# A change to a kernel

A Trainium2 kernel in raw Bass. Each change is traced through the code before it is run; then its result is given, and at the end why.

## The inputs

From the reference program:

~~~python
kernel_name = 'mk_xattn_ffn_d4_seqx_r8_f9d2dc'
~~~

The reference program's inputs, by name, type and shape:

~~~text
x: float32 [16, 128, 256]
ctx_2048: float32 [16, 128, 256]
fside_S2_0: float32 [128]
mask_SxS2_bc0: bool [128, 128]
mask_BxS2_bk0: bool [16, 128]
L0_xattn_Wq: float32 [256, 256]
L0_xattn_bq: float32 [256]
L0_xattn_Wk: float32 [64, 256]
L0_xattn_bk: float32 [64]
L0_xattn_Wv: float32 [64, 256]
L0_xattn_bv: float32 [64]
L0_xattn_Wo: float32 [256, 256]
L0_xattn_bo: float32 [256]
L0_ffn_w_gate: float32 [1024, 256]
L0_ffn_w_up: float32 [1024, 256]
L0_ffn_w_down: float32 [256, 1024]
L1_xattn_k: float32 [16, 256]
L1_ffn_w_norm: float32 [256]
L1_ffn_w_router: float32 [256, 32]
L1_ffn_w_gate: float32 [32, 256, 176]
L1_ffn_w_up: float32 [32, 256, 176]
L1_ffn_w_down: float32 [32, 176, 256]
L1_ffn_sw_gate: float32 [256, 704]
L1_ffn_sw_up: float32 [256, 704]
L1_ffn_sw_down: float32 [704, 256]
L1_ffn_w_shared_gate: float32 [256, 1]
L2_xattn_Wq: float32 [256, 256]
L2_xattn_Wk: float32 [64, 256]
L2_xattn_Wv: float32 [64, 256]
L2_xattn_Wfc: float32 [256, 256]
L2_xattn_bfc: float32 [256]
L2_ffn_Wr: float32 [16, 256]
L2_ffn_bias: float32 [16]
L2_ffn_Wg: float32 [16, 256, 128]
L2_ffn_Wu: float32 [16, 256, 128]
L2_ffn_Wd: float32 [16, 128, 256]
L2_ffn_sWg: float32 [256, 128]
L2_ffn_sWu: float32 [256, 128]
L2_ffn_sWd: float32 [128, 256]
L3_ffn_gate_kernel: float32 [256, 8]
L3_ffn_wi_0: float32 [8, 256, 256]
L3_ffn_wi_1: float32 [8, 256, 256]
L3_ffn_wo: float32 [8, 256, 256]
~~~

## The kernel

This version passes the check below. Parts that the changes do not touch are left out, as marked.

~~~python
import itertools
from contextlib import ExitStack, contextmanager
import numpy as np
import concourse.bass as bass
from concourse import mybir
P = 128
B = 16
T = B * P
D = 256
KC = D // P
H, HD = 32, 8
G = 8
# ... lines 13 to 63 left out
def after(t, n):
    return not isinstance(t, int) or t >= n
# ... lines 66 to 237 left out
def load_ahead(core, sp, b):
# ... lines 239 to 242 left out
    elif b == 3:
        sp.dma_start(core.had[:, :], core.dram["had"]).then_inc(core.had_in, 16)
        sp.dma_start(core.skip[:, :], core.dram["skip"].rearrange("(p a) -> p a", a=1)).then_inc(core.conv_in, 16)
    elif b < 4 + KC:
        sp.dma_start(core.ctxT[:, b - 4, :, :], core.dram["ctxT"][:, :, b - 4, :].rearrange("b p t -> p b t"))\
          .then_inc(core.conv_in, 16)
    elif b < 8:
# ... lines 250 to 254 left out
    core.experts[name] = (core.sb(f"{name}_w_gu_all", [P, E * KC * 2 * FE], F32, ctx),
                          core.sb(f"{name}_w_d_all", [FCH, E * (FE // FCH) * D], F32, ctx))
# ... lines 257 to 263 left out
def gqa_attention(core, name, w, masked):
    nc, dram = core.nc, core.dram
    with core.stage() as st:
# ... lines 267 to 302 left out
        (w_in, const_done, mask_done, xn_done, xnT_put, xnT_done, q_put, q_done, kv_put, kv_done, k_out,
         k_spread, v_put, v_done, s_put, max_done, exp_done, t_put, t_done_v, t_done_a, pv_put, o_done, r_put, attn_done,
         a_put, a_done, y_put, y_read, rstd_done) = (sem(n) for n in (
             "w_in", "const_done", "mask_done", "xn_done", "xnT_put", "xnT_done", "q_put", "q_done",
             "kv_put", "kv_done", "k_out", "k_spread", "v_put", "v_done", "s_put", "max_done", "exp_done", "t_put",
             "t_done_v", "t_done_a", "pv_put", "o_done", "r_put", "attn_done", "a_put", "a_done", "y_put", "y_read",
# ... lines 309 to 321 left out
        def wait_copied(eng, b, c, j):
            on_dve, on_act = copies(b, c, j)
            if (c, j) in by_act:
                eng.wait_ge(t_done_a, on_act)
            else:
                eng.wait_ge(t_done_v, on_dve)
# ... lines 328 to 377 left out
        def _(pool):
# ... lines 379 to 399 left out
            def quantise(step):
                if step == 0:
                    pool.wait_ge(scale_done, 1)
                n, part = step // 3, step % 3
# ... lines 404 to 407 left out
                elif part == 1:
# ... lines 409 to 411 left out
            if masked:
                pool.wait_ge(masks_done, 2)
                for b in range(B):
# ... lines 415 to 418 left out
                    for step in range(2 * b - 18, 2 * b - 16):
                        if 0 <= step < 9:
                            quantise(step)
# ... lines 422 to 424 left out
        def _(dve):
# ... lines 426 to 442 left out
            def find_max(b, c, j):
                n = b * G + 4 * c + j
                dve.wait_ge(s_put, n + 1)
                dve.tensor_reduce(neg_max[:, j, :], ps_s[j][:, :].rearrange("p (r k) -> p r k", r=R),
                                  AX.X, ALU.max, negate=True).then_inc(max_done, 1)
            def copy_probT(b, c, j):
                if (c, j) in by_act:
                    return
                dve.wait_ge(t_put, b * G + 4 * c + j + 1)
                if after(b, 1) and j == 0:
                    dve.wait_ge(pv_put, b * 2 + c - 1)
                dve.tensor_copy(probT[4 * c + j][:, :], ps_t[j % 2][:, :]).then_inc(t_done_v, 1)
            def weigh(b, u):
                dve.wait_ge(r_put, b + 1)
                o = ps_o[:, :].rearrange("p (h e) -> p h e", h=H)
                dve.reciprocal(recip[:, :], o[:, :, HD])
                dve.drain()
                dve.tensor_tensor(attn[u][:, :].rearrange("p (h d) -> p h d", h=H), o[:, :, 0:HD],
                                  recip[:, :].unsqueeze(2).broadcast_to([P, H, HD]), ALU.mult).then_inc(attn_done, 1)
# ... lines 462 to 481 left out
            def batch(b, u):
                if ahead(b, 2):
                    xn_of(b + 2)
                find_max(b, 0, 0)
                find_max(b, 0, 1)
                if after(b, 3):
                    take_y(b - 3)
                find_max(b, 0, 2)
                if after(b, 2):
                    weigh(b - 2, u)
                find_max(b, 0, 3)
                if masked and isinstance(b, int) and b == 0:
                    rows_from(FIRST, 10)
                if after(b, 1):
                    copy_probT(b - 1, 1, 0)
                    copy_probT(b - 1, 1, 1)
# ... lines 498 to 501 left out
                if after(b, 1):
                    copy_probT(b - 1, 1, 2)
                find_max(b, 1, 0)
                if after(b, 2):
                    copy_attnT(b - 2)
                find_max(b, 1, 1)
                if after(b, 1):
                    copy_probT(b - 1, 1, 3)
                find_max(b, 1, 2)
                copy_probT(b, 0, 0)
                find_max(b, 1, 3)
# ... lines 513 to 515 left out
                copy_probT(b, 0, 1)
                copy_probT(b, 0, 2)
                copy_probT(b, 0, 3)
                if masked and isinstance(b, int):
                    if 2 <= b <= 4:
                        sum_weights(b - 2, 1)
                    elif b == 6:
                        mean_weights()
                    elif b == 7:
# ... lines 525 to 533 left out
            weigh(B - 2, 0)
            copy_probT(B - 1, 1, 0)
            copy_probT(B - 1, 1, 1)
            add_to_x(B - 3)
            copy_attnT(B - 2)
            copy_probT(B - 1, 1, 2)
            copy_probT(B - 1, 1, 3)
            take_y(B - 2)
            add_to_x(B - 2)
            weigh(B - 1, 1)
# ... lines 544 to 549 left out
        def _(act):
# ... lines 551 to 583 left out
            def exps(b, c):
                for j in range(4):
                    n = b * G + 4 * c + j
                    act.wait_ge(max_done, n + 1)
                    if after(b, 1):
                        act.wait_ge(t_put, n - 7)
# ... lines 590 to 593 left out
            def copy_probT(b, c, j):
                if (c, j) not in by_act:
                    return
                act.wait_ge(t_put, b * G + 4 * c + j + 1)
                if after(b, 1):
                    act.wait_ge(pv_put, b * 2 + c - 1)
                act.activation(probT[4 * c + j][:, :], ps_t[j % 2][:, :], ACT.Copy).then_inc(t_done_a, 1)
            def copy_o(b):
                act.wait_ge(pv_put, b * 2 + 2)
                if after(b, 1):
                    act.wait_ge(r_put, b)
                act.activation(o_sb[:, :], ps_o[:, :], ACT.Copy).then_inc(o_done, 1)
            def batch(b, u):
# ... lines 607 to 610 left out
                if after(b, 1):
                    copy_probT(b - 1, 1, 1)
                exps(b, 1)
                if after(b, 1):
                    copy_o(b - 1)
# ... lines 616 to 618 left out
                copy_probT(b, 0, 3)
# ... lines 620 to 628 left out
            copy_probT(B - 1, 1, 1)
            copy_o(B - 1)
        @block.tensor
        def _(pe):
            def turn_xn(b):
# ... lines 634 to 636 left out
                elif b >= 2:
                    pe.wait_ge(v_done, b - 1)
                elif b:
# ... lines 640 to 680 left out
            def turn_prob(b, c, j):
                pe.wait_ge(exp_done, b * G + 4 * c + j + 1)
                if j >= 2:
                    wait_copied(pe, b, c, j - 2)
                elif c:
                    wait_copied(pe, b, 0, j + 2)
                elif after(b, 1):
                    wait_copied(pe, b - 1, 1, j + 2)
                for r in range(R):
                    last = pe.transpose(ps_t[j % 2][:, r * P:r * P + P], prob[4 * c + j][:, r * P:r * P + P],
                                        core.ident[:, :])
                last.then_inc(t_put, 1)
            def weigh_values(b, c, u):
                on_dve, on_act = copies(b, c, 3)
                pe.wait_ge(t_done_v, on_dve)
                if by_act:
                    pe.wait_ge(t_done_a, on_act)
# ... lines 698 to 705 left out
            def turn_o(b):
                pe.wait_ge(o_done, b + 1)
                for r in range(R):
                    last = pe.transpose(ps_o[:, r * P:r * P + P], o_sb[:, r * P:r * P + P], core.ident[:, :])
                last.then_inc(r_put, 1)
# ... lines 711 to 727 left out
            def batch(b, u):
# ... lines 729 to 731 left out
                if after(b, 2):
                    turn_o(b - 2)
                if after(b, 1):
                    turn_prob(b - 1, 1, 0)
                    turn_prob(b - 1, 1, 1)
# ... lines 737 to 742 left out
                    weigh_values(b - 1, 0, 1 - u)
                masks(b, 1, u, 2)
                if after(b, 1):
                    turn_prob(b - 1, 1, 2)
                masks(b, 1, u, 3)
                scores(b, 1, u)
                if after(b, 2):
                    turn_attn(b - 2, u)
                if after(b, 1):
                    turn_prob(b - 1, 1, 3)
                turn_prob(b, 0, 0)
                if ahead(b, 1):
                    masks(b + 1, 0, 1 - u, 0)
                if ahead(b, 2):
                    turn_xn(b + 2)
                    project_kv(b + 2, u)
                turn_prob(b, 0, 1)
                if ahead(b, 1):
                    masks(b + 1, 0, 1 - u, 1)
                if after(b, 1):
                    weigh_values(b - 1, 1, 1 - u)
                if ahead(b, 1):
                    masks(b + 1, 0, 1 - u, 2)
                turn_prob(b, 0, 2)
                turn_prob(b, 0, 3)
                if ahead(b, 1):
                    masks(b + 1, 0, 1 - u, 3)
            pe.wait_ge(w_in, 16 * n_loads)
            if not masked:
                project_kv(0, 0)
            turn_xn(0)
            project_q(0)
            turn_xn(1)
            project_kv(1, 1)
            for j in range(4):
                masks(0, 0, 0, j)
            over_tiles(pe, batch, lead=4)
            project_out(B - 3)
            turn_o(B - 2)
            turn_prob(B - 1, 1, 0)
            turn_prob(B - 1, 1, 1)
            weigh_values(B - 1, 0, 1)
            turn_attn(B - 2, 0)
            turn_prob(B - 1, 1, 2)
            turn_prob(B - 1, 1, 3)
            project_out(B - 2)
            weigh_values(B - 1, 1, 1)
            turn_o(B - 1)
            turn_attn(B - 1, 1)
            project_out(B - 1)
def channel_attention(core, name):
    nc, dram = core.nc, core.dram
    CH, CD = 8, 16
    with core.stage() as st:
        def sb(n, shape, dt=F32):
            return core.sb(f"{name}_{n}", shape, dt, st)
        def sem(n):
            return core.sem(f"{name}_{n}", st)
        ctxT = [sb(f"ctxT{u}", [P, KC, P]) for u in range(2)]
        ctx = [sb(f"ctx{u}", [P, D]) for u in range(2)]
        xn, shift = [sb(f"xn{u}", [P, D]) for u in range(2)], sb("shift", [P, B])
        six, mean_var, eps_pair = sb("six", [P, 6]), sb("mean_var", [P, 2]), sb("eps_pair", [P, 2])
        got_all, weight, from_slot = (core.carried[n] for n in ("got", "weight", "from_slot"))
        K = 2
        got = [got_all[:, r * K * D:(r + 1) * K * D].rearrange("p (k d) -> p k d", k=K) for r in range(RING)]
        q_head = [sb(f"q_head{u}", [P, 2, D]) for u in range(2)]
        v_aug = [sb(f"v_aug{u}", [P, KC, CH, 32]) for u in range(2)]
        neg_max = sb("neg_max", [P, 4, 2])
        prob = [sb(f"prob{s}", [P, W4]) for s in range(8)]
        probT = [sb(f"probT{s}", [P, W4]) for s in range(8)]
        o_sb = [sb(f"o_sb{c}", [P, D]) for c in range(2)]
        recip = sb("recip", [P, 2, 4])
        attn = [sb(f"attn{u}", [P, 2, P]) for u in range(2)]
        ps_s = [core.ps(f"{name}_ps_s{s}", [P, W4], F32, st) for s in range(4)]
        ps_t = [core.ps(f"{name}_ps_t{s}", [P, W4], F32, st) for s in range(2)]
        ps_o = core.ps(f"{name}_ps_o", [P, D], F32, st)
        ps_out = core.ps(f"{name}_ps_out", [P, D], F32, st)
        (const_done, combined, var_done, q_spread, v_done, s_put, max_done, exp_done, t_put, t_done_v, t_done_a, pv_put, o_done,
         r_put, attn_done, a_put, x_done) = (sem(n) for n in (
             "const_done", "combined", "var_done", "q_spread", "v_done", "s_put", "max_done", "exp_done", "t_put",
# ... lines 823 to 828 stand in the diff
        def _(sp):
            def load_ctx(b, u):
                sp.dma_start(ctxT[u][:, :, :], dram["ctxT"][bass.ds(b, 1)].rearrange("a p c t -> p (a c) t"))\
                  .then_inc(ctx_in[u], 16)
                sp.dma_start(ctx[u][:, :], dram["ctx"][bass.ds(b, 1)].rearrange("a p d -> p (a d)"))\
                  .then_inc(ctx_in[u], 16)
            load_ctx(0, 0)
            load_ctx(1, 1)
            with sp.Fori(0, (B - 2) // 2) as i:
                for u in range(2):
                    sp.wait_ge(s_put, i * (2 * CH) + (u + 1) * CH)
                    sp.wait_ge(v_done, i * 2 + u + 1)
                    load_ctx(i * 2 + u + 2, u)
            load_experts(core, sp, "l3f")
        @block.gpsimd
        def _(pool):
            for u in range(2):
                pool.memset(v_aug[u][:, :, :, :], 0.0).then_inc(const_done, 1)
            pool.wait_ge(const_done, 2)
            for u in range(2):
                pool.memset(v_aug[u][:, :, :, CD], 1.0).then_inc(const_done, 1)
            pool.memset(eps_pair[:, 0:1], 0.0).then_inc(const_done, 1)
            pool.memset(eps_pair[:, 1:2], LN_EPS).then_inc(const_done, 1)
            def gather(t):
                for k in range(K):
                    pool.indirect_dma_start(
                        out=got[t % RING][:, k, :], out_offset=None, in_=core.results[0:core.carried_rows, :],
                        in_offset=bass.IndirectOffsetOnAxis(ap=from_slot[:, t, k:k + 1], axis=0))\
                        .then_inc(core.gathered[t % RING], 16)
            def combine(t):
                pool.wait_ge(core.gathered[t % RING], core.carried_before[t % RING] + (t // RING + 1) * 16 * K)
                for k in range(K):
                    pool.tensor_scalar(got[t % RING][:, k, :], got[t % RING][:, k, :], weight[:, t, k:k + 1], 1.0,
                                       ALU.mult, ALU.mult)
                for k in range(K):
                    pool.drain()
                    last = pool.tensor_tensor(core.xt(t), core.xt(t), got[t % RING][:, k, :], ALU.add)
                last.then_inc(combined, 1)
            def find_rstd(lo, hi):
                if lo:
                    pool.wait_ge(var_done, hi - READY)
                pool.tensor_tensor(core.rstd[:, lo:hi], core.stats[:, lo:hi, 1] if lo else core.var_eps[:, lo:hi],
                                   core.minus_half[:, lo:hi], ALU.pow)
                pool.drain()
                for t in range(lo, hi):
                    pool.tensor_scalar(shift[:, t:t + 1], core.stats[:, t, 0:1], core.rstd[:, t:t + 1], -1.0,
                                       ALU.mult, ALU.mult)
                pool.drain()
            def spread(b, u):
                if b >= READY:
                    find_rstd(b, b + 1)
                pool.tensor_scalar(xn[u][:, :], core.xt(b), core.rstd[:, b:b + 1], shift[:, b:b + 1], ALU.mult, ALU.add)
                if b >= 2:
                    pool.wait_ge(s_put, b * CH - CH)
                pool.drain()
                pool.tensor_tensor(q_head[u][:, :, :], xn[u][:, :].unsqueeze(1).broadcast_to([P, 2, D]),
                                   core.odd_head_of_row[:, :].unsqueeze(2).broadcast_to([P, 2, D]), ALU.mult)\
                    .then_inc(q_spread, 1)
            find_rstd(0, READY)
            spread(0, 0)
            spread(1, 1)
            for t in range(RING, RING + READY):
                gather(t)
            for b in range(2, B):
                t = b + READY - 2
                if t < B:
                    combine(t)
                if t + RING < B:
                    pool.drain()
                    gather(t + RING)
                spread(b, b % 2)
        @block.vector
        def _(dve):
            def look_at(t):
                dve.wait_ge(combined, t - (READY - 1))
                dve.bn_stats(six[:, :], core.xt(t))
            def gather_stats():
                dve.bn_aggr(mean_var[:, :], six[:, :])
            def keep_stats(t):
                dve.tensor_tensor(core.stats[:, bass.ds(t, 1), :].rearrange("p a s -> p (a s)"), mean_var[:, :],
                                  eps_pair[:, :], ALU.add).then_inc(var_done, 1)
            def find_max(b, c, j):
                dve.wait_ge(s_put, b * CH + 4 * c + j + 1)
# ... lines 912 to 918 stand in the diff
            def weigh(b, u, c):
                dve.wait_ge(r_put, b * 2 + c + 1)
                o = ps_o[:, :].rearrange("p (m h e) -> p m h e", m=2, h=4)
                dve.reciprocal(recip[:, :, :], o[:, :, :, CD])
                dve.drain()
                if c == 0 and after(b, 2):
                    dve.wait_ge(a_put, b - 1)
                out = attn[u][:, :, :].rearrange("p m (h two d) -> p m h two d", two=2, d=CD)
                dve.tensor_tensor(out[:, :, :, c, :], o[:, :, :, 0:CD],
                                  recip[:, :, :].unsqueeze(3).broadcast_to([P, 2, 4, CD]), ALU.mult).then_inc(attn_done, 1)
            def add_to_x(b):
                dve.wait_ge(a_put, b + 1)
# ... lines 931 to 974 stand in the diff
            finish_rows(dve, core, B - 1, B)
        @block.scalar
        def _(act):
            def values(b, u):
                ctx_loaded(act, b, u)
                if after(b, 2):
                    act.wait_ge(pv_put, b * 2 - 2)
                act.activation(v_aug[u][:, :, :, 0:CD], ctxT[u][:, :, :].rearrange("p c (h d) -> p c h d", h=CH),
                               ACT.Copy).then_inc(v_done, 1)
            def exps(b, c, j):
# ... lines 985 to 997 stand in the diff
            def copy_o(b, c):
                act.wait_ge(pv_put, b * 2 + c + 1)
                if after(b, 1):
                    act.wait_ge(r_put, b * 2 + c - 1)
# ... lines 1002 to 1025 stand in the diff
        def _(pe):
            def scores(b, c, u):
                if c == 0:
                    ctx_loaded(pe, b, u)
                    pe.wait_ge(q_spread, b + 1)
                for m in range(2):
                    for j in range(4):
                        rows = slice(32 * j, 32 * j + 32)
                        if m == 0 and (c or after(b, 1)):
                            pe.wait_ge(exp_done, b * CH + 4 * c + j - 3)
                        mm = pe.matmul(ps_s[j][:, m * D:m * D + D], q_head[u][rows, c, m * P:m * P + P], ctx[u][rows, :],
                                       start=True, stop=True)
                        if m:
                            mm.then_inc(s_put, 1)
# ... lines 1040 to 1047 stand in the diff
                                            prob[4 * c + j][:, m * D + k * P:m * D + k * P + P], core.ident[:, :])
                last.then_inc(t_put, 1)
            def weigh_values(b, c, u):
                pe.wait_ge(t_done_a, b * 4 + 2 * c + 2)
                pe.wait_ge(t_done_v, b * 4 + 2 * c + 2)
                if c == 0:
                    pe.wait_ge(v_done, b + 1)
                if c or after(b, 1):
                    pe.wait_ge(attn_done, b * 2 + c)
                for k in range(2):
                    for j in range(4):
                        last = pe.matmul(ps_o[32 * j:32 * j + 32, :], v_aug[u][:, k, 2 * j + c, :],
                                         probT[4 * c + j][:, k * D:k * D + D], start=(k == 0), stop=(k == 1))
                last.then_inc(pv_put, 1)
            def turn_o(b, c):
                pe.wait_ge(o_done, b * 2 + c + 1)
                for m in range(2):
                    last = pe.transpose(ps_o[:, m * P:m * P + P], o_sb[c][:, m * P:m * P + P], core.ident[:, :])
                last.then_inc(r_put, 1)
            def turn_attn(b, u):
                pe.wait_ge(attn_done, b * 2 + 2)
                if after(b, 1):
                    pe.wait_ge(x_done, b)
                for m in range(2):
                    last = pe.transpose(ps_out[:, m * P:m * P + P], attn[u][:, m, :], core.ident[:, :])
# ... lines 1073 to 1102 stand in the diff
            turn_o(B - 1, 1)
            turn_attn(B - 1, 1)
MAGIC = 1.5 * 2.0 ** 23
def hadamard_ffn(core, name):
    nc, dram = core.nc, core.dram
    with core.stage() as st:
        def sb(n, shape, dt=F32):
            return core.sb(f"{name}_{n}", shape, dt, st)
        def sem(n):
            return core.sem(f"{name}_{n}", st)
        wq, w_mean = core.w_int, core.w_mean
        gate_w, up_w = (wq[n][:, :].rearrange("p (c f) -> p c f", c=KC) for n in range(2))
        down_w = wq[2][:, :].rearrange("p (c f) -> p c f", c=NF)
        had = core.had
        magic, clip_at, top_level = (sb(n, [P, 1]) for n in ("magic", "clip_at", "top_level"))
        xn = [sb(f"xn{u}", [P, D]) for u in range(2)]
        xr = sb("xr", [P, D])
        shift = sb("shift", [P, B])
        xq = sb("xq", [P, D], BF16)
        xqT = [sb(f"xqT{u}", [P, KC, P], BF16) for u in range(2)]
        a_max, a_rec = ([sb(f"{n}{u}", [P, 1]) for u in range(2)] for n in ("a_max", "a_rec"))
        deq = [sb(f"deq{u}", [P, 2]) for u in range(2)]
        b_max, b_rec = sb("b_max", [P, 1]), sb("b_rec", [P, 1])
        b_deq = [sb(f"b_deq{u}", [P, 1]) for u in range(2)]
        gate = sb("gate", [P, FF])
        prod = [sb(f"prod{u}", [P, FF]) for u in range(2)]
        fly = sb("fly", [P, FF])
        mixed = [sb(f"mixed{u}", [P, FF]) for u in range(2)]
        mixedT = sb("mixedT", [P, FF])
        hq = sb("hq", [P, FF], BF16)
        hqT = sb("hqT", [P, FF], BF16)
        ps_g = core.ps(f"{name}_ps_g", [P, FF], F32, st)
        ps_u = core.ps(f"{name}_ps_u", [P, FF], F32, st)
        ps_t = core.ps(f"{name}_ps_t", [P, W4], F32, st)
        ps_q = core.ps(f"{name}_ps_q", [P, W4], F32, st)
        ps_f = core.ps(f"{name}_ps_f", [P, FF], F32, st)
        ps_hqT = ps_q[:, 0:D].bitcast(BF16)
        first_xqT, later_xqT = (ps[:, 0:P].bitcast(BF16) for ps in (ps_q, ps_g))
        def ps_xqT(t):
            return first_xqT if isinstance(t, int) and t < 4 else later_xqT
        ps_y = ps_q[:, D:2 * D]
        (const_done, xq_done, deq_done, xqT_put, xqT_done, gate_put,
         up_put, silu_done, prod_done, mixed_done, mixT_put, mixT_done, had_put, b_scale, round_done, hq_done,
         hqT_put, hqT_done, y_put, x_done) = (sem(n) for n in (
             "const_done", "xq_done", "deq_done", "xqT_put",
             "xqT_done", "gate_put", "up_put", "silu_done", "prod_done", "mixed_done", "mixT_put", "mixT_done",
             "had_put", "b_scale", "round_done", "hq_done", "hqT_put", "hqT_done", "y_put", "x_done"))
        rstd_done, shift_done, normed, x_scaled, x_rounded = (sem(n) for n in (
            "rstd_done", "shift_done", "normed", "x_scaled", "x_rounded"))
        zeroed = sem("zeroed")
        block = st.enter_context(nc.Block())
        @block.sync
        def _(sp):
            sp.wait_ge(zeroed, 1)
            sp.dma_start(core.results[:, :].rearrange("(n p) d -> p n d", p=P),
                         core.zeros[:, :].unsqueeze(1).broadcast_to([P, 4 * B + 1, D])).then_inc(core.cleared, 16)
        @block.gpsimd
        def _(pool):
            rstd_in_parts(pool, core, rstd_done)
            pool.memset(core.zeros[:, :], 0.0).then_inc(zeroed, 1)
            for n, value in ((magic, MAGIC), (clip_at, MAGIC + 127.0), (top_level, 127.0)):
                pool.memset(n[:, :], value).then_inc(const_done, 1)
            def butterflies(t, u):
                pool.wait_ge(prod_done, t + 1)
                if after(t, 2):
                    pool.wait_ge(mixT_put, 2 * t - 2)
                for n, (src, dst) in enumerate(((prod[u], fly), (fly, prod[u]), (prod[u], mixed[u]))):
                    v, o = (m[:, :].rearrange("p (a two c) -> p a two c", two=2, c=P << n) for m in (src, dst))
                    if n:
                        pool.drain()
                    pool.tensor_tensor(o[:, :, 0, :], v[:, :, 0, :], v[:, :, 1, :], ALU.add)
                    last = pool.tensor_tensor(o[:, :, 1, :], v[:, :, 0, :], v[:, :, 1, :], ALU.subtract)
                last.then_inc(mixed_done, 1)
            over_tiles(pool, butterflies)
        @block.vector
        def _(dve):
            def shifts(lo, hi):
                dve.scalar_tensor_tensor(out=shift[:, lo:hi], in0=core.stats[:, lo:hi, 0], scalar=-1.0, in1=core.rstd[:, lo:hi],
                                         op0=ALU.mult, op1=ALU.mult).then_inc(shift_done, 1)
            def measure_x(t, u):
# ... lines 1183 to 1417 left out
def gated_long_conv(core, name):
# ... lines 1419 to 1421 left out
    with core.stage() as st:
# ... lines 1423 to 1435 left out
        with ExitStack() as ph:
# ... lines 1437 to 1460 left out
            def _(dve):
# ... lines 1462 to 1475 left out
                def weigh(b, r):
                    u = r % 2
                    dve.wait_ge(sum_put, b + 1)
                    if after(b, 2):
                        dve.wait_ge(skipped, b - 1)
                    dve.tensor_tensor(skip_row[u][:, :], ps_sum[u][:, 0:D], ctx[r][:, :], ALU.mult)\
                       .then_inc(weighed, 1)
                def tile(b, r):
                    if ahead(b, 1):
                        gate(b + 1, (r + 1) % RING)
                    weigh(b, r)
# ... lines 1487 to 1613 left out
def moe_ffn(core, name, E, K, FE, capacity=None, shared=0, rms=False, biased=False, renorm=False, top_softmax=False,
# ... lines 1615 to 1626 left out
    with core.stage() as st:
# ... lines 1628 to 1643 left out
        before, onesb = sb("before", [P, P], BF16), sb("onesb", [P, P], BF16)
# ... lines 1645 to 1831 left out
        def _(pool):
# ... lines 1833 to 1849 left out
            pool.memset(before[:, :], 1.0).then_inc(const_done, 1)
            pool.memset(onesb[:, :], 1.0).then_inc(const_done, 1)
            pool.wait_ge(const_done, 3)
            pool.affine_select(out=before[:, :], in_=before[:, :], compare_op=ALU.is_gt, fill=0.0, base=0,
# ... lines 1854 to 1905 left out
        def _(dve):
# ... lines 1907 to 2160 left out
            elif not final:
# ... lines 2162 to 2262 left out
        def _(pe):
# ... lines 2264 to 2278 left out
            def shared_gu(n):
# ... lines 2280 to 2283 left out
                elif n >= 2:
# ... lines 2285 to 2323 left out
            for d in range(B):
                last = pe.matmul(ps_p[:, 0:B * E], onesb[:, :] if d else before[:, :], flat[:, (B - d) * E:(2 * B - d) * E],
# ... lines 2326 to 2441 left out
    core.second_sb = {n: core.sb(f"l2a_{n}", shape, F32, ctx) for n, shape in (
        ("wq", [P, KC, D]), ("wkv", [P, KC, P]), ("ctxT0", [P, KC, P]))}
    core.second_sem = {n: ctx.enter_context(core.nc.semaphore(f"l2a_{n}")) for n in ("w_in", "ctx_in0")}
# ... lines 2445 to 2451 left out
    core.carried = {"got": core.sb("l2f_got", [P, RING * K * D], F32, ctx),
                    "weight": core.sb("l2f_weight", [P, B, K], F32, ctx),
                    "from_slot": core.sb("l2f_from_slot", [P, B, K], U32, ctx)}
def build(nc, dram, out, stages):
    with ExitStack() as ctx:
        core = Core(nc, ctx, dram)
        core.out = out
# ... lines 2459 to 2537 left out
~~~

## The check

Each version is built for the chip and then run in the instruction-level simulator with its race detector on. The run must end, and the outputs must be finite and agree with the reference within bounds. A version can fail by a data race, a semaphore race, a deadlock, NaN or inf, wrong values, a read of memory that it has not written, or a refusal by the build. The simulator fills memory that was never written with NaN and refuses most reads of bytes that still belong to an earlier tile.

## Change 1, to the kernel above

~~~diff
--- before.py
+++ after.py
@@ -823,6 +823,9 @@
              "t_done_v", "t_done_a", "pv_put", "o_done", "r_put", "attn_done", "a_put", "x_done"))
         ctx_in = [sem(f"ctx_in{u}") for u in range(2)]
         block = st.enter_context(nc.Block())
+        TURN = (2, 1, 4, 3)
+        def turned(b, c, j):
+            return b * CH + 4 * c + TURN[j]
         def ctx_loaded(eng, b, u):
             eng.wait_ge(ctx_in[u], (b - u) * 16 + 32)
         @block.sync
@@ -912,7 +915,7 @@
                 dve.tensor_reduce(neg_max[:, j, :], ps_s[j][:, :].rearrange("p (r k) -> p r k", r=2),
                                   AX.X, ALU.max, negate=True).then_inc(max_done, 1)
             def copy_probT(b, c, j):
-                dve.wait_ge(t_put, b * CH + 4 * c + j + 1)
+                dve.wait_ge(t_put, turned(b, c, j))
                 if after(b, 1):
                     dve.wait_ge(pv_put, b * 2 + c - 1)
                 dve.tensor_copy(probT[4 * c + j][:, :], ps_t[j % 2][:, :]).then_inc(t_done_v, 1)
@@ -931,44 +934,40 @@
                 dve.tensor_tensor(core.xt(b), core.xt(b), ps_out[:, :], ALU.add).then_inc(x_done, 1)
                 dve.drain()
                 row_stats(dve, core, b)
-            def step(b, u, c):
-                find_max(b, c, 0)
-                find_max(b, c, 1)
-                if c:
-                    if after(b, 1):
-                        weigh(b - 1, 1 - u, 0)
-                elif after(b, 2):
-                    weigh(b - 2, u, 1)
-                find_max(b, c, 2)
-                before = (b, 0) if c else (b - 1, 1)
-                if c or after(b, 1):
-                    copy_probT(*before, 1)
-                find_max(b, c, 3)
-                if c or after(b, 1):
-                    copy_probT(*before, 3)
             def batch(b, u):
                 look = after(b, READY - 2) and ahead(b, 2)
+                for j in range(3):
+                    find_max(b, 0, j)
+                if after(b, 1):
+                    copy_probT(b - 1, 1, 3)
+                find_max(b, 0, 3)
+                if after(b, 1):
+                    copy_probT(b - 1, 1, 2)
+                    weigh(b - 1, 1 - u, 0)
                 if look:
                     look_at(b + 2)
-                step(b, u, 0)
+                for j in range(3):
+                    find_max(b, 1, j)
+                copy_probT(b, 0, 3)
+                find_max(b, 1, 3)
+                if look:
+                    gather_stats()
                 if after(b, 2):
                     add_to_x(b - 2)
-                elif look:
+                copy_probT(b, 0, 2)
+                if look:
                     dve.drain()
-                if look:
-                    gather_stats()
-                step(b, u, 1)
-                if look:
                     keep_stats(b + 2)
+                if after(b, 1):
+                    weigh(b - 1, 1 - u, 1)
             dve.wait_ge(const_done, 6)
             over_tiles(dve, batch, n=B - 2)
             batch(B - 2, 0)
             batch(B - 1, 1)
-            weigh(B - 2, 0, 1)
-            copy_probT(B - 1, 1, 1)
             copy_probT(B - 1, 1, 3)
+            copy_probT(B - 1, 1, 2)
+            weigh(B - 1, 1, 0)
             add_to_x(B - 2)
-            weigh(B - 1, 1, 0)
             finish_rows(dve, core, 0, B - 1)
             weigh(B - 1, 1, 1)
             add_to_x(B - 1)
@@ -985,13 +984,13 @@
                 n = b * CH + 4 * c + j
                 act.wait_ge(max_done, n + 1)
                 if after(b, 1):
-                    act.wait_ge(t_put, n - 7)
+                    act.wait_ge(t_put, turned(b - 1, c, j))
                 for m in range(2):
                     last = act.activation(prob[4 * c + j][:, m * D:m * D + D], ps_s[j][:, m * D:m * D + D], ACT.Exp,
                                           bias=neg_max[:, j, m:m + 1])
                 last.then_inc(exp_done, 1)
             def copy_probT(b, c, j):
-                act.wait_ge(t_put, b * CH + 4 * c + j + 1)
+                act.wait_ge(t_put, turned(b, c, j))
                 if after(b, 1):
                     act.wait_ge(pv_put, b * 2 + c - 1)
                 act.activation(probT[4 * c + j][:, :], ps_t[j % 2][:, :], ACT.Copy).then_inc(t_done_a, 1)
@@ -1002,24 +1001,21 @@
                 act.activation(o_sb[c][:, :], ps_o[:, :], ACT.Copy).then_inc(o_done, 1)
             def batch(b, u):
                 for c in range(2):
-                    before = (b, 0) if c else (b - 1, 1)
+                    if c or after(b, 1):
+                        copy_probT(*((b, 0) if c else (b - 1, 1)), 0)
                     exps(b, c, 0)
                     exps(b, c, 1)
-                    if c or after(b, 1):
-                        copy_probT(*before, 0)
+                    if after(b, 1):
+                        copy_o(b - 1, c)
                     exps(b, c, 2)
                     exps(b, c, 3)
-                    if c or after(b, 1):
-                        copy_probT(*before, 2)
-                    if after(b, 1):
-                        copy_o(b - 1, c)
+                    copy_probT(b, c, 1)
                     if c == 1 and ahead(b, 1):
                         values(b + 1, 1 - u)
             act.wait_ge(const_done, 6)
             values(0, 0)
             over_tiles(act, batch)
             copy_probT(B - 1, 1, 0)
-            copy_probT(B - 1, 1, 2)
             copy_o(B - 1, 0)
             copy_o(B - 1, 1)
         @block.tensor
@@ -1040,8 +1036,10 @@
             def turn_prob(b, c, j):
                 n = b * CH + 4 * c + j
                 pe.wait_ge(exp_done, n + 1)
-                if c or j >= 2 or after(b, 1):
-                    pe.wait_ge((t_done_a, t_done_v)[j % 2], b * 4 + 2 * c + j // 2)
+                if j >= 2:
+                    pe.wait_ge(t_done_a, b * 4 + 2 * c + 4 - j)
+                elif c or after(b, 1):
+                    pe.wait_ge(t_done_v, b * 4 + 2 * c - j)
                 for m in range(2):
                     for k in range(2):
                         last = pe.transpose(ps_t[j % 2][:, k * D + m * P:k * D + m * P + P],
@@ -1073,30 +1071,30 @@
                 last.then_inc(a_put, 1)
             def batch(b, u):
                 scores(b, 0, u)
-                if after(b, 2):
-                    turn_o(b - 2, 1)
                 if after(b, 1):
                     turn_prob(b - 1, 1, 0)
-                    turn_prob(b - 1, 1, 1)
                     weigh_values(b - 1, 0, 1 - u)
+                    turn_prob(b - 1, 1, 3)
                     turn_prob(b - 1, 1, 2)
-                    turn_prob(b - 1, 1, 3)
                 if after(b, 2):
                     turn_attn(b - 2, u)
+                turn_prob(b, 0, 1)
+                if after(b, 1):
+                    turn_o(b - 1, 0)
                 scores(b, 1, u)
-                if after(b, 1):
-                    turn_o(b - 1, 0)
                 turn_prob(b, 0, 0)
-                turn_prob(b, 0, 1)
                 if after(b, 1):
                     weigh_values(b - 1, 1, 1 - u)
+                turn_prob(b, 0, 3)
                 turn_prob(b, 0, 2)
-                turn_prob(b, 0, 3)
+                turn_prob(b, 1, 1)
+                if after(b, 1):
+                    turn_o(b - 1, 1)
             over_tiles(pe, batch)
-            turn_o(B - 2, 1)
-            for j in range(4):
-                turn_prob(B - 1, 1, j)
+            turn_prob(B - 1, 1, 0)
             weigh_values(B - 1, 0, 1)
+            turn_prob(B - 1, 1, 3)
+            turn_prob(B - 1, 1, 2)
             turn_attn(B - 2, 0)
             turn_o(B - 1, 0)
             weigh_values(B - 1, 1, 1)
~~~

### Trace

1. Hunks in order.
   - `TURN = (2, 1, 4, 3)` and `turned(b, c, j)` are new: a map from a probability block to its `t_put` count.
   - DVE `copy_probT` waits on `turned`.
   - DVE `batch` is rewritten. `step` goes, the copies become j = 3, 2, `weigh(b-1,·,1)` moves into batch b, and `look_at`, `gather_stats`, `keep_stats`, `add_to_x` and the drains move (`six`, `mean_var`, `neg_max`, `probT`, `attn`). The DVE tail is reordered.
   - ACT `exps` and `copy_probT` wait on `turned`; ACT `batch` now copies j = 1, 0, and its tail loses one copy.
   - PE `turn_prob` has new `t_done_a`/`t_done_v` waits on `ps_t[0..1]`. PE `batch` and its tail are reordered.

2. Does `TURN` match PE's order? In batch b, PE issues turns (b,0,1), (b,0,0), (b,0,3), (b,0,2), (b,1,1); in batch b+1 it issues (b,1,0), (b,1,3), (b,1,2). Each group therefore runs 1, 0, 3, 2, giving j=1→1, 0→2, 3→3, 2→4. Block (0,1,1) is count 0+4+1 = 5, the fifth turn. The tail gives (15,1,0), (15,1,3), (15,1,2) = 126, 127, 128. The map is right.

3. `ps_t` reuse. ACT copies j=1 then 0, with counts 4b+2c+1 and +2; in the tail (15,1,0) is the 64th. DVE copies j=3 then 2, with the same count form.
   - Turn j=3 overwrites `ps_t[1]` after j=1 and waits `t_done_a` ≥ 4b+2c+1.
   - Turn j=2 overwrites `ps_t[0]` after j=0 and waits +2.
   - Turn j=1 needs the previous group's j=3 copy and waits `t_done_v` ≥ 4b+2c−1, exactly that one.
   - Turn j=0 needs the previous j=2 copy and waits 4b+2c.
   
   For b=0, c=0 turns j=1 and j=0 need no such wait. Both banks are closed by these lines.

4. `prob` and `probT` reuse. `exps(b,c,j)` waits `turned(b-1,c,j)`, the last reader of `prob[4c+j]`. `copy_probT` waits `pv_put` ≥ 2b+c−1, which is `weigh_values(b-1,c)`, the last reader of `probT[4c+j]`. `weigh_values(b,c)` waits both counters at 4b+2c+2, covering all four copies. `exps` still runs j in order, so `exp_done` indices are unchanged.

5. `ps_o` and `attn`. PE order is `weigh_values(b-1,0)`, `turn_o(b-1,0)`, `weigh_values(b-1,1)`, `turn_o(b-1,1)`. Each `weigh_values` waits `attn_done` ≥ 2b+c in its own b, the preceding DVE weigh, and each `turn_o` waits `o_done` from ACT's read. `weigh(b-1,·,0)` waits `a_put` ≥ b−2, that is `turn_attn(b-3)`, before writing the same `attn` slot. `v_aug` is rewritten by `values(b+1)` after `pv_put` ≥ 2b, which is `weigh_values(b-1,1)`, its last reader. All close.

6. Deadlock, batch 0. PE: scores(0,0), turn(0,0,1), scores(0,1), which needs `exp_done` 1..4, turn(0,0,0), then turn(0,0,3) needing `t_done_a` 1. ACT runs four exps, copies (0,0,1) at `t_put` 1 and (0,0,0) at 2. DVE runs find_max(0,1,0..2), then copy (0,0,3) at `t_put` 3, then find_max(0,1,3). PE turn(0,1,1) needs `t_done_v` 1, that copy, and `exp_done` 6. ACT's last copy needs `t_put` 5. It moves.

7. Deadlock, a middle batch b=6. PE turn(5,1,3) needs `t_done_a` 23, ACT's last copy in batch 5. Turn(5,1,2) needs 24, ACT's first copy in batch 6, fed by turn(5,1,0). Turn(6,0,1) needs `t_done_v` 23, the DVE copy (5,1,3), which follows only find_max(6,0,0..2). `turn_o(5,0)` needs copy_o(5,0), which ACT reaches after exps (6,0,0) and (6,0,1). DVE weigh(5,·,0) then gives `attn_done` 11 for `weigh_values(5,1)`. `turn_attn(4)` needs `attn_done` 10 and `x_done` 4, both from DVE batch 5. DVE's last weigh(5,·,1) needs `r_put` 12, PE's last step. No cycle.

8. Tail. `turn_attn(14)` needs `attn_done` 30, from weigh(14,·,1) in DVE batch 15, and `x_done` 14, from add_to_x(13) there. weigh(15,·,0) needs `r_put` 31, which PE issues after `turn_attn(14)`; add_to_x(14) then gives `x_done` 15 for `turn_attn(15)`. It ends.

9. Does `gather_stats` still read a finished `six`? `look_at` writes it by `dve.bn_stats(six[:, :], core.xt(t))` without any semaphore increment; `gather_stats` reads it by `dve.bn_aggr(mean_var[:, :], six[:, :])`. In the old code, for b ≥ 2 `add_to_x(b - 2)`, with its `dve.drain()`, stood between them; for a smaller b, `elif look: dve.drain()` did, even though four find_max and two copies already intervened. Every trip had a drain.
   
   The new order is `weigh(b-1,·,0)` (its drain comes before), `look_at(b + 2)`, find_max(b,1,0..2), `copy_probT(b, 0, 3)`, find_max(b,1,3), `gather_stats()`. None of these contains a drain, and `add_to_x` now comes after the read.

10. Could a wait in that span imply that `bn_stats` finished? `find_max(b,1,j)` waits `s_put` from scores(b,1,·), which depend on `exp_done` (b,0,·) and so on find_max(b,0,·), issued before `look_at`. `copy_probT(b,0,3)` waits turn(b,0,3). Its PE predecessors wait `attn_done` 2b−1 from weigh(b-1,·,0), `t_done_v` up to 4b, and ACT copies fed by batch-b group 0, all from DVE work before `look_at`. find_max(b,1,0) increments `max_done` later, but nothing DVE waits on before `gather_stats` descends from it. No completion edge runs from `bn_stats` to `bn_aggr`.

11. Does queue order supply it? The Trainium skill's VectorE page says the per-op pipeline flush does not make a same-engine read-after-write safe; it adds that one intervening op removed the stale read it measured on silicon. Silicon may therefore return good values here, but that is a distance observation and not an ordering edge. The kernel orders dependent DVE pairs with `dve.drain()`, as between `reciprocal` and `tensor_tensor`. The check needs an order, and this pair has none.

12. Remaining statistics path: `mean_var` is written by `gather_stats` and read by `keep_stats` after the new `if look: dve.drain()`, so that pair is ordered. The next `look_at` write of `six` comes behind that drain. `keep_stats(b+2)` in batch b needs nothing later than batch b, so Pool's `spread(b+2)` is fed in time.

13. Weighing: turn counts, bank reuse and liveness all close. The one open point is `six`: written by `bn_stats`, read by `bn_aggr`, with the drain between them removed on every trip where `look` holds. A race detector that asks for a drain or a semaphore meets it at the first such trip. The residual doubt is whether the detector credits the five intervening instructions. The forecast is a data race on `six`.

Verdict before the run: it fails with a data race (chance of passing: 24 in 100).

### Result

The version failed with a data race.

~~~text
RaceCondition: Single-core race (core 0)
READ(l3a_six) without proper synchronization with prior op WRITE(l3a_six) which is DVE instruction #1796, but this READ is only synchronized with DVE instructions through #1795.
Prior Instruction I-11877 : DVE BNStats wait:S[l3a_combined]>=1 out=[dt.float32@l3a_six_set:[[6, 128], [1, 6]]] in=[dt.float32@x_rows_set+768:[[4096, 128], [1, 256]]] 
Current Instruction I-11889 : DVE BNStatsAggregate out=[dt.float32@l3a_mean_var_set:[[2, 128], [1, 2]]] in=[dt.float32@l3a_six_set:[[6, 128], [1, 6]]] 
~~~

## Trying a fix

Step 9 found this fault. `BNStats`, instruction #1796, is `look_at` writing `l3a_six`; `BNStatsAggregate` is `gather_stats`, synchronized only through #1795. `S[l3a_combined]>=1` marks the first `look` trip. A drain directly before `gather_stats()` covers every such trip, including those without `add_to_x`.

~~~diff
--- before.py
+++ after.py
@@ -952,4 +952,5 @@
                 find_max(b, 1, 3)
                 if look:
+                    dve.drain()
                     gather_stats()
                 if after(b, 2):
~~~

The drain makes `bn_stats` finish before `bn_aggr` reads `six`; the later drain already orders `mean_var` before `keep_stats`. It changes no semaphore count and waits only on earlier DVE work, so it adds no cycle. The remaining risk is a hidden second race, chiefly in the tail, where `finish_rows` now follows `add_to_x(B - 2)` directly. The final printed pair already had that adjacency, so a pass is likely. Chance of passing: 88 in 100.

The patched version passed the check.

The run confirms the cure; the patched version was not run on a chip. The pair gets the order it lacked, and the whole change stands. Each `look` trip gains one drain. A drain directly after `look_at(b + 2)` would also lie between write and read. The pass also dispels the forecast's doubt about the tail; the body of `finish_rows` is left out, so the printed code alone could not settle it.

## Why change 1 failed

The rule comes from the message: a same-engine read needs a synchronizing instruction after the write, and intervening DVE instructions are not one. Before the change, `add_to_x(b - 2)` or the `elif look: dve.drain()` branch supplied it.

On a chip the Trainium skill's VectorE page says one intervening DVE op removed the stale reads it measured; five stand here. Harm is therefore unlikely, though this instruction pair was not run there. On this the message is stricter than the page's measurement.

The trace in hindsight. Steps 9 to 11 decided it: they looked for a drain, then for a wait, and refused to count instruction distance as an edge. Recounted, the five intervening instructions, `turned` 126 to 128, `t_done_a` 23 and 24, `t_done_v` 23 and `attn_done` 11 all hold. The result settles the doubt left in step 13: the detector gives no credit for the intervening DVE instructions. The trace named no second fault, and the patched version passes with the new turn order and counts.

To carry over. When DVE work is reordered, check for each buffer passed between two DVE instructions that a `dve.drain()`, or a wait that implies that the write has finished, still lies between write and read. The drain may be hidden in a helper such as `add_to_x` or `weigh`.
